# A change to a kernel

A Trainium2 kernel in raw Bass. Each change is traced through the code before it is run; then its result is given, and at the end why.

## The inputs

From the reference program:

~~~python
kernel_name = 'mk_adaln_attn_ffn_d1_seqx_r8_6647e6'
~~~

The reference program's inputs, by name, type and shape:

~~~text
x: float32 [4, 256, 128]
fside_Bx1x1024x16_0: float32 [4, 1, 128, 16]
cond_1024: float32 [4, 128]
L0_cond_W: float32 [128, 128]
L0_cond_fc_bias: float32 [128]
L0_attn_Wq: float32 [128, 1024]
L0_attn_Wkv: float32 [128, 2048]
L0_attn_Wo: float32 [1024, 128]
L0_attn_bo: float32 [128]
L0_attn_rel_emb: float32 [129, 64]
L0_cond2_W_z: float32 [128, 128]
L0_cond2_U_z: float32 [128, 128]
L0_cond2_C_z: float32 [128, 128]
L0_cond2_b_z: float32 [128]
L0_cond2_W_r: float32 [128, 128]
L0_cond2_U_r: float32 [128, 128]
L0_cond2_C_r: float32 [128, 128]
L0_cond2_b_r: float32 [128]
L0_cond2_W: float32 [128, 128]
L0_cond2_U: float32 [128, 128]
L0_cond2_C: float32 [128, 128]
L0_cond2_b: float32 [128]
L0_ffn_gate_w: float32 [8, 128]
L0_ffn_w_gate: float32 [8, 64, 128]
L0_ffn_w_up: float32 [8, 64, 128]
L0_ffn_w_down: float32 [8, 128, 64]
~~~

## The kernel

This version passes the check below. Parts that the changes do not touch are left out, as marked.

~~~python
from contextlib import ExitStack
import concourse.bass as bass
from concourse import mybir
F32 = mybir.dt.float32
F16 = mybir.dt.float16
BF16 = mybir.dt.bfloat16
U32 = mybir.dt.uint32
ALU = mybir.AluOpType
ACT = mybir.ActivationFunctionType
B, T, D = 4, 256, 128
RANK = 16
HEADS, DH = 16, 64
PAIRS = HEADS // 2
INNER = HEADS * DH
POS = 64
RELS = 2 * POS + 1
SCALE = DH ** -0.5
EXPERTS, HID = 8, 64
LOWEST = 3.0e38
SPLIT = 4096.0
CT = 32
CHUNKS = T // CT
ROWS = CT * B
UNITS = CHUNKS * 4 * B
QUADS = UNITS // 4
EW = T + CT - 1
PITCH = EW + 1
E_RING, SKEW_RING, POS_RING, Q_RING, Z_RING = 3, 4, 12, 8, 3
LEAD = 22
PREP_LEAD = 32
PROJ_LAG = 17
WIDE = 60
FILLER = 512
TILES = B * T // 128
JOBS = (("q", 0, 0), ("q", 1, 1), ("rel", 0, 2), ("k", 0, 3), ("k", 1, 0), ("A", 0, 1), ("A", 1, 2), ("R", 0, 7), ("R", 1, 6),
        ("A", 2, 3), ("A", 3, 0), ("R", 2, 5), ("R", 3, 2), ("R", 4, 7), ("R", 5, 6),
        ("v", 0, 3), ("v", 1, 0), ("y", 0, 5), ("y", 1, 2), ("B", 0, 7), ("B", 1, 6), ("B", 2, 3), ("B", 3, 0))
SLOW_AT, FAST_AT, FAST_STEP = 190, 222, 5
FAST_PE = {0: (0, 1), 1: (2, 3), 2: (4, 5), 3: (6, 7), 4: (8,), 10: (19,), 11: (21,), 12: (23, 24), 13: (25, 27), 14: (28,)}
FAST_DVE = {1: (2,), 2: (4, 6), 3: (8,), 4: (11,), 6: (15,), 10: (17,)}
FAST_ACT = {2: (6,), 4: (10,), 5: (14,), 11: (22,), 12: (26,), 15: (30,)}
LAST_DVE = {1: (2,), 2: (4, 6), 3: (8,), 4: (10, 12), 6: (14, 16), 10: (18, 20)}
FAST_LEN = 16
F_BANKS = ((6, 7), (2, 3), (4, 5))
GM_WHOLE, AH_WHOLE = range(1, TILES - 1), range(1, TILES - 2)
def build(nc, x, side, cond, w_cond, fc_bias, wq, wkv, wo, bo, rel,
          w_z, u_z, c_z, b_z, w_r, u_r, c_r, b_r, w_c, u_c, c_c, b_c,
          gate_w, w_gate, w_up, w_down, out):
    with ExitStack() as ctx:
        def sb(name, shape, dt=F32):
            return ctx.enter_context(nc.sbuf_tensor(name, shape, dt))
        def sem(name):
            return ctx.enter_context(nc.semaphore(name))
        bank = [ctx.enter_context(nc.psum_tensor(f"bank{i}", [128, 512], F32)) for i in range(8)]
        skew = nc.dram_tensor("skew", (SKEW_RING, 128, 4, PITCH), F32, kind="Internal").ap()
        ident = sb("ident", [128, 128])
        flip = sb("flip", [128, 128])
        iota = sb("iota", [128, EXPERTS])
        zeros = sb("zeros", [128, 512], F16)
        x_nat = sb("x_nat", [128, B * T // 128, D])
        f_nat = sb("f_nat", [128, B, RANK])
        cond_nat = sb("cond_nat", [B, D])
        w_nat = sb("w_nat", [128, D])
# ... lines 64 to 85 left out
        wvT = sb("wvT", [128, PAIRS, D])
        qk = sb("qk", [128, HEADS, D])
        qr = sb("qr", [128, HEADS, RELS])
        vo = sb("vo", [128, HEADS, D])
        far = sb("far", [128, CHUNKS, HEADS])
# ... lines 91 to 107 left out
        trz = sb("trz", [128, 2, 2, B])
        st = {n: sb(n, [128, 2, WIDE if dt == F16 else B], dt) for n, dt in (
            ("hh", F32), ("q8", F32), ("b1", F16), ("b8", F32), ("b2", F16), ("z8", F32), ("g8", F32))}
        h0 = sb("h0", [128, 1, B])
# ... lines 112 to 128 left out
        ld = {n: sem(f"ld_{n}") for n in ("x", "cond", "rel", "wq", "wkv", "wo", "gru", "ffn")}
        consts, zeros_ok = sem("consts"), sem("zeros_ok")
        setup_pe, setup_act, setup_dve = sem("setup_pe"), sem("setup_act"), sem("setup_dve")
        job_pe, job_act, job_dve = sem("job_pe"), sem("job_act"), sem("job_dve")
        yc_ok, far_done, far_ok = sem("yc_ok"), sem("far_done"), sem("far_ok")
        vb_done, vb_ok, u_self, u_ok = sem("vb_done"), sem("vb_ok"), sem("u_self"), sem("u_ok")
        pr_done, fill_ok, fill_act = sem("pr_done"), sem("fill_ok"), sem("fill_act")
        e_act, e_dve, q_act, q_dve = sem("e_act"), sem("e_dve"), sem("q_act"), sem("q_dve")
        e_stored = [sem(f"e_stored{i}") for i in range(SKEW_RING)]
        pos_in = [sem(f"pos_in{i}") for i in range(POS_RING)]
# ... lines 139 to 149 left out
        gm_ok, th_ok, sg_ok, ah_ok, aT_ok, y_ok = (sem(n) for n in ("gm_ok", "th_ok", "sg_ok", "ah_ok", "aT_ok", "y_ok"))
# ... lines 151 to 153 left out
        yc2 = yc[:, :, :, :].rearrange("p c b t -> p c (b t)")
# ... lines 155 to 159 left out
        def job_heads(kind, a):
            if kind == "R":
                return [a % 2 + 2 * h for h in range(3 * (a // 2), min(PAIRS, 3 * (a // 2) + 3))]
            return [a % 2 + 2 * h for h in range(4 * (a // 2), 4 * (a // 2) + 4)]
        def job_move(copy, kind, a, src):
            if kind in ("q", "k", "v"):
                return copy({"q": wqT, "k": wkT, "v": wvT}[kind][:, 4 * a:4 * a + 4, :].rearrange("p u d -> p (u d)"), src[:, :])
            if kind == "rel":
                return copy(relT[:, 0:2 * POS], src[:, 0:2 * POS])
            if kind == "y":
                return copy(y_nat[:, 4 * a:4 * a + 4, :].rearrange("p u d -> p (u d)"), src[:, :])
            heads = job_heads(kind, a)
            n = RELS if kind == "R" else D
            return copy({"A": qk, "R": qr, "B": vo}[kind][:, heads[0]:heads[-1] + 1:2, :],
                        src[:, 0:n * len(heads)].rearrange("p (h d) -> p h d", d=n))
        def x_bank(duo):
            return bank[1] if duo < PREP_LEAD // 2 and duo % 2 else bank[4]
        def window(q):
            c0 = q // 4 * CT
            return max(0, c0 - CT), max(0, CT - c0), min(2 * POS, EW + CT - c0)
        def e_move(copy, duo):
            q, h = duo // 2, 2 * (duo % 2)
            at, k0, k1 = window(q)
            return copy(e_sb[:, q % E_RING, h:h + 2, at:at + k1 - k0],
                        x_bank(duo)[:, 0:256].rearrange("p (h k) -> p h k", h=2)[:, :, k0:k1])
        def fill_left(copy, q, h0_, h1):
            left = window(q)[0]
            return copy(e_sb[:, q % E_RING, h0_:h1, 0:left],
                        far[:, q // 4, 4 * (q % 4) + h0_:4 * (q % 4) + h1].unsqueeze(2).broadcast_to([128, h1 - h0_, left]))
        def fill_right(copy, q):
            right = EW - window(q)[0] - window(q)[2] + window(q)[1]
            return copy(e_sb[:, q % E_RING, :, EW - right:EW],
                        e_sb[:, q % E_RING, :, EW - right - 1:EW - right].broadcast_to([128, 4, right]))
        def q_move(copy, duo):
            q, h = duo // 2, 2 * (duo % 2)
            return copy(qp3[:, q % Q_RING, :, h:h + 2], x_bank(duo)[:, 256:512].rearrange("p (h n) -> p n h", h=2))
        def tiles_at(t, of):
            if SLOW_AT <= t < SLOW_AT + CT and not (of is FAST_DVE and t - SLOW_AT in (11, 15, 17)):
                yield 0, t - SLOW_AT
            for tau in range(1, TILES):
                step = t - (T if tau == TILES - 1 else FAST_AT + FAST_STEP * (tau - 1))
                for k in of.get(step, ()):
                    yield tau, k
        def upto(tau, half, whole):
            before = sum(1 if i in whole else 2 for i in range(tau))
            return before + (1 if tau in whole else half + 1)
        def f_bank(tau, j):
            return bank[F_BANKS[tau % 3][j]]
        def seed(copy, c, gate):
            return copy(pre(gate, c, 0, 128).rearrange("p (t b) -> p t b", b=B), vbias[:, gate:gate + 1, :].broadcast_to([128, CT, B]))
        def by_act(duo):
            return duo // 2 + 1 if duo < PREP_LEAD // 2 else duo + 1 - PREP_LEAD // 4
        def by_dve(duo):
            return min((duo + 1) // 2, PREP_LEAD // 4)
        def s_bank(n):
            return bank[7] if n < LEAD and n % 2 else bank[2]
        def t_bank(n):
            return bank[0] if n < LEAD - 1 and n % 2 else bank[3]
        def z_part(n):
            return bank[6][:, 256:384] if n < LEAD - 2 else bank[3][:, 256:384]
        def pre(gate, c, k, n=B):
            at = (256 if gate == 2 else 0) + c % 2 * 128 + k * B
            return bank[0 if gate == 0 else 1][:, at:at + n]
        @block.sync
        def _(sp):
# ... lines 225 to 237 left out
            def load_ffn():
                sp.dma_start(gate_nat[:, :], gate_w).then_inc(ld["ffn"], 16)
                for j, w_ in enumerate((w_gate, w_up)):
                    sp.dma_start(ffn_nat[:, j, :].rearrange("p (a d) -> p a d", a=4),
                                 w_.rearrange("e n d -> (e n) d").rearrange("(a p) d -> p a d", p=128)).then_inc(ld["ffn"], 16)
                sp.dma_start(ffn_nat[:, 2, :].rearrange("p (e n) -> p e n", e=EXPERTS),
                             w_down.rearrange("e d n -> d e n")).then_inc(ld["ffn"], 16)
            def skew_quad(q):
                sp.wait_ge(e_act, by_act(2 * q + 1))
                sp.wait_ge(e_dve, by_dve(2 * q + 1))
                sp.wait_ge(fill_ok, min(q + 1, PREP_LEAD // 4))
                if q >= PREP_LEAD // 4:
                    sp.wait_ge(fill_act, 2 * (q - PREP_LEAD // 4) + 2)
                for n in range(4 * (q - SKEW_RING), 4 * (q - SKEW_RING) + 4):
                    if n >= 0:
                        sp.wait_ge(pos_in[n % POS_RING], 16 * (n // POS_RING + 1))
                sp.dma_start(skew[q % SKEW_RING, :, :, 0:EW], e_sb[:, q % E_RING, :, 0:EW]).then_inc(e_stored[q % SKEW_RING], 16)
            def unskew_unit(n):
                q, b = n // 4, n % 4
                if b == 0:
                    sp.wait_ge(e_stored[q % SKEW_RING], 16 * (q // SKEW_RING + 1))
                if n >= POS_RING:
                    sp.wait_ge(s_ready, n - POS_RING + 1)
                src = skew[q % SKEW_RING]
                src = bass.AP(tensor=src.tensor, offset=src.offset + b * CT * 4 * PITCH + CT - 1,
                              ap=[[4 * PITCH - 1, CT], [PITCH, 4], [1, T]])
                sp.dma_start(pos[:, n % POS_RING, :], src).then_inc(pos_in[n % POS_RING], 16)
            def store(tau):
                sp.wait_ge(y_ok, tau + 1)
                sp.dma_start(out[:, tau * CT:(tau + 1) * CT, :].rearrange("b t d -> t b d"), y_out[:, :]).then_inc(stored, 16)
            for q in range(QUADS):
                skew_quad(q)
                for b in range(4):
                    unskew_unit(4 * q + b)
                if q == 4:
                    load_ffn()
            for tau in range(TILES):
                store(tau)
            sp.wait_ge(stored, 16 * TILES)
        @block.gpsimd
        def _(pool):
            pool.memset(ident[:, :], 0.0).then_inc(consts, 1)
            pool.memset(flip[:, :], 0.0).then_inc(consts, 1)
            pool.wait_ge(consts, 2)
            pool.affine_select(out=ident[:, :], in_=ident[:, :], compare_op=ALU.not_equal, fill=1.0,
                               base=0, pattern=[[-1, 128]], channel_multiplier=1).then_inc(consts, 1)
            pool.affine_select(out=flip[:, :], in_=flip[:, :], compare_op=ALU.not_equal, fill=1.0,
                               base=-127, pattern=[[1, 128]], channel_multiplier=1).then_inc(consts, 1)
            for e in range(EXPERTS):
                pool.memset(iota[:, e:e + 1], float(e))
            pool.memset(zeros[:, :], 0.0).then_inc(zeros_ok, 1)
            pool.wait_ge(setup_act, 6)
            for c in range(CHUNKS):
                pool.tensor_copy(yc[:, c, :, :], yT[:, :].rearrange("p (b t) -> p b t", b=B)[:, :, c * CT:(c + 1) * CT]).then_inc(yc_ok, 1)
            def fill(q):
                if q >= E_RING:
                    pool.wait_ge(e_stored[(q - E_RING) % SKEW_RING], 16 * ((q - E_RING) // SKEW_RING + 1))
                pool.wait_ge(e_act, by_act(2 * q + 1))
                pool.wait_ge(e_dve, by_dve(2 * q + 1))
                fill_right(pool.tensor_copy, q).then_inc(fill_ok, 1)
            for q in range(4):
                fill(q)
            pool.wait_ge(ld["gru"], 208)
            pool.tensor_copy(parts[:, 0, :], wu[:, 0, :]).then_inc(u_self, 1)
            pool.wait_ge(u_self, 1)
            pool.tensor_tensor(up32[:, :], wu[:, 0, :], parts[:, 0, :], ALU.subtract).then_inc(u_self, 1)
            pool.wait_ge(u_self, 2)
            pool.tensor_copy(parts[:, 1, :], up32[:, :]).then_inc(u_self, 1)
            pool.wait_ge(u_self, 3)
            pool.tensor_tensor(parts[:, 2, :], up32[:, :], parts[:, 1, :], ALU.subtract).then_inc(u_self, 1)
            for j in range(2):
                pool.tensor_scalar(u32[:, j, :], wu[:, j, :], 0.5 / SPLIT, None, ALU.mult).then_inc(u_ok, 1)
            pool.tensor_scalar(uc[:, :], wu[:, 2, :], 0.25 / SPLIT, None, ALU.mult).then_inc(u_ok, 1)
            pool.wait_ge(u_self, 4)
            pool.tensor_scalar(uw[:, :, :], parts[:, :, :], -0.25 / SPLIT, None, ALU.mult).then_inc(u_ok, 1)
            for q in range(4, PREP_LEAD // 4):
                fill(q)
        @block.tensor
        def _(pe):
            def mm(o, w_, x_, start=True, stop=True):
                return pe.matmul(o, w_, x_, start=start, stop=stop, skip_group_check=True)
            def free(j):
                at_bank = JOBS[j][2]
                for last in range(j):
                    if JOBS[last][2] == at_bank and last % 2 == 0:
                        pe.wait_ge(job_act, last // 2 + 1)
                    elif JOBS[last][2] == at_bank:
                        pe.wait_ge(job_dve, last // 2 + 1)
            def job(j):
                kind, a, at_bank = JOBS[j]
                o = bank[at_bank]
                free(j)
                if kind in ("q", "k", "v"):
                    w_ = wq_sb if kind == "q" else wkv_sb
                    at = (4 * a + (PAIRS if kind == "v" else 0)) * 128
                    for i in range(4):
                        ins = pe.transpose(o[:, i * 128:(i + 1) * 128], w_[:, at + i * 128:at + (i + 1) * 128], ident[:, :])
                elif kind == "rel":
                    ins = pe.transpose(o[:, 0:128], rel_nat[:, :, :].rearrange("p a d -> p (a d)"), flip[:, :])
                else:
                    for i in range(4):
                        ins = pe.transpose(o[:, i * 128:(i + 1) * 128], yT[:, (4 * a + i) * 128:(4 * a + i + 1) * 128], ident[:, :])
                ins.then_inc(job_pe, 1)
            def both_halves(j):
                kind, a, _ = JOBS[j]
                free(j)
                free(j + 1)
                heads = job_heads(kind, a)
                for i, even in enumerate(heads):
                    for e in range(2):
                        h, o, half = even + e, bank[JOBS[j + e][2]], slice(e * DH, e * DH + DH)
                        if kind == "A":
                            ins = mm(o[:, i * D:(i + 1) * D], wqT[half, h // 2, :], wkT[half, h // 2, :])
                        elif kind == "R":
                            ins = mm(o[:, i * RELS:(i + 1) * RELS], wqT[half, h // 2, :], relT[half, :])
                        else:
                            ins = mm(o[:, i * D:(i + 1) * D], wvT[half, h // 2, :], wo_sb[half, h // 2, :])
                        if i == len(heads) - 1:
                            ins.then_inc(job_pe, 1)
            pe.wait_ge(consts, 4)
            pe.wait_ge(ld["x"], 16)
            for s in range(2):
                for k in range(4):
                    ins = pe.transpose(bank[s][:, k * 128:(k + 1) * 128], x_nat[:, s * 4 + k, :], ident[:, :])
                ins.then_inc(setup_pe, 1)
            pe.wait_ge(ld["cond"], 64)
            pe.transpose(bank[2][:, 0:128], w_nat[:, :], ident[:, :])
            pe.transpose(bank[2][:, 128:128 + B], cond_nat[:, :], ident[0:B, 0:B]).then_inc(setup_pe, 1)
            for b in range(B):
                ins = pe.transpose(bank[3][0:RANK, b * 128:(b + 1) * 128], f_nat[:, b, :], ident[:, :])
            ins.then_inc(setup_pe, 1)
            pe.wait_ge(ld["wq"], 16)
            pe.wait_ge(setup_dve, 1)
            job(0)
            pe.wait_ge(setup_act, 2)
            for b in range(B):
                ins = mm(bank[5][:, b * 128:(b + 1) * 128], fT[:, b, :], fT[:, b, :])
            ins.then_inc(setup_pe, 1)
            pe.wait_ge(setup_dve, 2)
# ... lines 377 to 380 left out
            for b in range(B):
                mm(bank[7 - b][:, 0:T], mix[:, b, :], xT[:, b * T:(b + 1) * T]).then_inc(setup_pe, 1)
            pe.wait_ge(ld["wkv"], 16)
            job(3)
            job(4)
            pe.wait_ge(job_act, 3)
            pe.wait_ge(job_dve, 2)
            def prep(m):
                c, h, duo, e = m // HEADS, m % HEADS, m // 2, m % 2
                if e == 0:
                    before = duo - 2 if duo <= PREP_LEAD // 2 else duo - 1
                    if before >= 0 and (before % 2 == 0 or before >= PREP_LEAD // 2):
                        pe.wait_ge(e_act, by_act(before))
                        pe.wait_ge(q_act, by_act(before))
                    elif before >= 0:
                        pe.wait_ge(e_dve, by_dve(before))
                        pe.wait_ge(q_dve, by_dve(before))
                    if h == 0:
                        pe.wait_ge(yc_ok, c + 1)
                o = x_bank(duo)
                _, k0, k1 = window(m // 4)
                mm(o[:, e * 128 + k0:e * 128 + k1], yc2[:, c, :], qr[:, h, k0:k1])
                ins = mm(o[:, 256 + e * 128:256 + (e + 1) * 128], qk[:, h, :], yc2[:, c, :])
                if e == 1:
                    ins.then_inc(pr_done, 1)
            def scores(n):
                q, b = n // 4, n % 4
                pe.wait_ge(q_act, by_act(2 * q + 1))
                pe.wait_ge(q_dve, by_dve(2 * q + 1))
                if n >= 2:
                    pe.wait_ge(s_ready, n - 1 if n <= LEAD else n)
                mm(s_bank(n)[:, 0:T], qp2[:, q % Q_RING, b, :], yT[:, b * T:(b + 1) * T]).then_inc(s_done, 1)
            def transposes(n):
                pe.wait_ge(pn_ok, n + 1)
                if n < LEAD - 1 and n >= 2:
                    pe.wait_ge(pt_ok, n - 1)
                if n >= LEAD - 1:
                    pe.wait_ge(z_ok, n)
                for r in range(2):
                    ins = pe.transpose(t_bank(n)[:, r * 128:(r + 1) * 128], p_sb[:, n % 2, r * 128:(r + 1) * 128], ident[:, :])
                ins.then_inc(t_done, 1)
            def values(n):
                b = n % 4
                pe.wait_ge(pt_ok, n + 1)
                if n >= 1:
                    pe.wait_ge(z_ok, n)
                for r in range(2):
                    ins = mm(z_part(n), y_nat[:, 2 * b + r, :], pt_sb[:, n % 2, r * 128:(r + 1) * 128], start=(r == 0), stop=(r == 1))
                ins.then_inc(v_done, 1)
            def project(m):
                q, h = m // 4, m % HEADS
                if m % 4 == 0:
                    pe.wait_ge(z_ok, m + 4)
                if h == 0 and m:
                    pe.wait_ge(x1_ready, m // HEADS)
                mm(bank[5][:, 0:128], vo[:, h, :], z2[:, q % Z_RING, m % 4, :], start=(h == 0), stop=(h == HEADS - 1)).then_inc(pj_done, 1)
            both_halves(5)
            pe.wait_ge(setup_act, 4)
# ... lines 439 to 462 left out
            both_halves(21)
            for m in range(12, HEADS):
                prep(m)
            pe.wait_ge(yc_ok, CHUNKS)
            pe.wait_ge(job_act, 11)
            pe.wait_ge(job_dve, 9)
            for c in range(2, CHUNKS):
                ins = mm(bank[6][:, c * HEADS:(c + 1) * HEADS], yc2[:, c, :], qr[:, :, 2 * POS])
            ins.then_inc(far_done, 1)
            pe.wait_ge(ld["gru"], 208)
            for k in range(3):
                ins = mm(bank[5][:, 4 * k:4 * k + 4], wc[:, k, :], condT[:, :])
            ins.then_inc(vb_done, 1)
            pe.wait_ge(job_act, 12)
            pe.wait_ge(job_dve, 11)
            pe.wait_ge(far_ok, 1)
            for n in range(LEAD):
                if n == LEAD - 1:
                    pe.wait_ge(zeros_ok, 1)
                    pe.wait_ge(u_ok, 4)
                    pe.wait_ge(pt_ok, LEAD - 2)
                    pe.wait_ge(e_dve, PREP_LEAD // 4)
                    pe.wait_ge(q_dve, PREP_LEAD // 4)
                    for k in range(2):
                        ins = mm(bank[k][:, :], uw[:, 0, :], zeros[:, :])
                    ins.then_inc(bits_set, 1)
                scores(n)
                if n < PREP_LEAD - HEADS:
                    prep(HEADS + n)
                if n >= 2:
                    values(n - 2)
                if n >= 1:
                    transposes(n - 1)
                if n == 6:
                    pe.wait_ge(vb_ok, 1)
                if n >= 6:
                    project(n - 6)
            def filler(t=0):
                tau, free = (t - FAST_AT) // FAST_STEP, bank[4]
                if tau >= 1:
                    pe.wait_ge(gm_ok, upto(tau, 1, GM_WHOLE))
                    free = f_bank(tau, 0)
                mm(free[:, 0:FILLER], uw[:, 0, :], zeros[:, 0:FILLER])
            def gate_input(c, gate):
                mm(pre(gate, c, 0, 128), wx[:, gate, :], x1f[:, c * 128:(c + 1) * 128], start=False)
            pe.wait_ge(e_act, PREP_LEAD // 4)
            pe.wait_ge(q_act, PREP_LEAD // 4)
            for k in range(4):
                filler()
            pe.wait_ge(x1_ready, 1)
            pe.wait_ge(seed_ok, 1)
            pe.wait_ge(gru_init, 1)
            gate_input(0, 0)
            def weights(t):
                if t in (1, 3, 5, 7, 13, 15):
                    i = (1, 3, 5, 7, 13, 15).index(t)
                    j, half = i // 2, i % 2
                    if i == 0:
                        pe.wait_ge(ld["ffn"], 64)
                        pe.wait_ge(z_ok, LEAD - 2)
                        pe.wait_ge(s_ready, LEAD)
                    if i == 4:
                        pe.wait_ge(w_ok, 2)
                    for k in range(2 * half, 2 * half + 2):
                        ins = pe.transpose(bank[6 + j % 2][:, k * 128:(k + 1) * 128], ffn_nat[:, j, k * 128:(k + 1) * 128], ident[:, :])
                    ins.then_inc(w_done, 1)
                if t == 17:
                    pe.wait_ge(w_ok, 4)
                    pe.transpose(bank[7][:, 0:EXPERTS], gate_nat[:, :], ident[0:EXPERTS, 0:EXPERTS]).then_inc(w_done, 1)
            def tile_stage(tau, k):
                rows = slice(tau * 128, (tau + 1) * 128)
                f1, f2 = f_bank(tau, 0), f_bank(tau, 1)
                if k == 0:
                    pe.wait_ge(w_ok, 7)
                    pe.wait_ge(d8_ok, (tau + 1) * CT + 1)
                    if tau == 1:
                        pe.wait_ge(z_ok, UNITS)
                        pe.wait_ge(s_ready, UNITS)
                    if tau == 2:
                        pe.wait_ge(x1_ready, CHUNKS)
                    if tau >= 3:
                        pe.wait_ge(y_ok, tau - 2)
                    mm(f2[:, 0:EXPERTS], hf[:, rows], gateT[:, :]).then_inc(lg_done, 1)
                if 1 <= k < 5:
                    q = k - 1
                    if q == 0 and tau >= 3:
                        pe.wait_ge(aT_ok, 2 * tau - 4)
                    ins = mm(f1[:, q * 128:(q + 1) * 128], hf[:, rows], ffnT[:, 0, q * 128:(q + 1) * 128])
                    if q == 3:
                        ins.then_inc(g_done, 1)
                if 5 <= k < 9:
                    q = k - 5
                    if q == 0:
                        pe.wait_ge(lg_ok, tau + 1)
                    ins = mm(f2[:, q * 128:(q + 1) * 128], hf[:, rows], ffnT[:, 1, q * 128:(q + 1) * 128])
                    if q == 3:
                        ins.then_inc(u_done, 1)
                if k in (19, 21):
                    half = (k - 19) // 2
                    pe.wait_ge(ah_ok, upto(tau, half, AH_WHOLE))
                    for q in range(2 * half, 2 * half + 2):
                        ins = pe.transpose(f1[:, q * 128:(q + 1) * 128], sg[:, tau % 2, 2 * q:2 * q + 2, :].rearrange("p e n -> p (e n)"), ident[:, :])
                    ins.then_inc(at_done, 1)
                if k == 23:
                    pe.wait_ge(ah_ok, upto(tau, 1, AH_WHOLE))
                    mm(f2[:, 0:D], x1f[:, rows], ident[:, :], stop=False)
                if k in (24, 25, 27, 28):
                    q = (24, 25, 27, 28).index(k)
                    pe.wait_ge(aT_ok, 2 * tau + 1 + q // 2)
                    ins = mm(f2[:, 0:D], aT[:, q, :], ffnT[:, 2, q * 128:(q + 1) * 128], start=False, stop=(q == 3))
                    if q == 3:
                        ins.then_inc(y_done, 1)
            def between(t):
                s, late = (t - 1) // 2, list(tiles_at(t - 1, FAST_PE))[2:] if t > FAST_AT else []
                if t % 2 == 1 and LEAD + s < UNITS:
                    scores(LEAD + s)
                elif t and t % 2 == 0 and PREP_LEAD + s < UNITS:
                    prep(PREP_LEAD + s)
                elif t and not late:
                    if t % 2 == 0 and s == UNITS - PREP_LEAD:
                        pe.wait_ge(e_act, by_act(UNITS // 2 - 1))
                        pe.wait_ge(q_act, by_act(UNITS // 2 - 1))
                    filler(t)
                for tau, k in late:
                    tile_stage(tau, k)
            def beside(t):
                s, there = t // 2, 0
                if t % 2 == 0 and LEAD + s - 2 < UNITS:
                    values(LEAD + s - 2)
                    there += 2
                if t % 2 == 1:
                    if LEAD + s - 1 < UNITS:
                        transposes(LEAD + s - 1)
                        there += 1
                    if s == 0:
                        project(PROJ_LAG - 1)
                    if PROJ_LAG + s < UNITS:
                        project(PROJ_LAG + s)
                        there += 1
                if t < CT:
                    weights(t)
                for tau, k in list(tiles_at(t, FAST_PE))[:2]:
                    tile_stage(tau, k)
                    there += 1
                for _ in range(2 - there):
                    filler(t)
            for t in range(T):
                c, k = divmod(t, CT)
                now, before = t % 2, 1 - t % 2
                d8 = hist[:, t - 1:t, :] if t else h0[:, :, :]
                if k == CT - 1 and c + 1 < CHUNKS:
                    pe.wait_ge(x1_ready, c + 2)
                    pe.wait_ge(seed_ok, c + 2)
                    gate_input(c + 1, 0)
                between(t)
                pe.wait_ge(b1_ok, t + 1)
                for j in range(3):
                    mm(pre(0, c, k, WIDE), uw[:, j, :], st["b1"][:, before, :], start=False)
                pe.wait_ge(b2_ok, t + 1)
                for j in range(2):
                    mm(pre(0, c, k, WIDE), uw[:, j, :], st["b2"][:, before, :], start=False)
                pe.wait_ge(g8_ok, t + 1)
                mm(pre(0, c, k), u32[:, 0, :], st["g8"][:, before, :], start=False).then_inc(r_pre, 1)
                if k == CT - 1 and c + 1 < CHUNKS:
                    gate_input(c + 1, 1)
                if t == 0:
                    gate_input(c, 1)
                if k == 0:
                    gate_input(c, 2)
                pe.wait_ge(d8_ok, t + 1)
                mm(pre(1, c, k), u32[:, 1, :], d8, start=False).then_inc(z_pre, 1)
                beside(t)
                pe.wait_ge(q8_ok, t + 1)
                pe.wait_ge(tz_ok, t + 1)
                mm(pre(2, c, k), uc[:, :], st["q8"][:, now, :], start=False).then_inc(c_pre, 1)
            for t in range(T, T + FAST_LEN):
                for tau, k in tiles_at(t, FAST_PE):
                    tile_stage(tau, k)
        @block.scalar
        def _(act):
            act.dma_start(w_nat[:, :], w_cond).then_inc(ld["cond"], 16)
            act.dma_start(cond_nat[:, :], cond).then_inc(ld["cond"], 16)
            act.dma_start(cols[:, 0:1], col(fc_bias)).then_inc(ld["cond"], 16)
            act.dma_start(wq_sb[:, :], wq).then_inc(ld["wq"], 16)
            act.dma_start(wkv_sb[:, :], wkv).then_inc(ld["wkv"], 16)
            cp = lambda o, i: act.activation(o, i, ACT.Copy)
            def job(j):
                kind, a, at_bank = JOBS[j]
                act.wait_ge(job_pe, j + 1)
                job_move(cp, kind, a, bank[at_bank]).then_inc(job_act, 1)
            act.wait_ge(consts, 4)
            act.activation(act_pad[:, :], ident[:, 0:1], ACT.Gelu)
            act.wait_ge(setup_pe, 3)
            cp(wT[:, :], bank[2][:, 0:128]).then_inc(setup_act, 1)
# ... lines 657 to 665 left out
            def move_e(duo):
                q = duo // 2
                act.wait_ge(pr_done, duo + 1)
                if q >= E_RING:
                    act.wait_ge(e_stored[(q - E_RING) % SKEW_RING], 16 * ((q - E_RING) // SKEW_RING + 1))
                e_move(cp, duo).then_inc(e_act, 1)
            def move_q(duo):
                q = duo // 2
                act.wait_ge(pr_done, duo + 1)
                if q >= Q_RING:
                    act.wait_ge(s_done, 4 * (q - Q_RING) + 4)
                q_move(cp, duo).then_inc(q_act, 1)
            def fill(q, second):
                if not second:
                    act.wait_ge(e_stored[(q - E_RING) % SKEW_RING], 16 * ((q - E_RING) // SKEW_RING + 1))
                act.wait_ge(far_ok, 1)
                if window(q)[2] + window(q)[0] - window(q)[1] >= EW:
                    ins = fill_left(cp, q, 2 if second else 0, 4 if second else 2)
                elif second:
                    act.wait_ge(e_act, by_act(2 * q + 1))
                    ins = fill_right(cp, q)
                else:
                    ins = fill_left(cp, q, 0, 4)
                ins.then_inc(fill_act, 1)
            def exps(n):
                act.wait_ge(s_ready, n + 1)
                if n >= 2:
                    act.wait_ge(t_done, n - 1)
                act.activation(p_sb[:, n % 2, :], s_sb[:, n % 2, :], ACT.Exp, bias=nmax[:, n % 8:n % 8 + 1], scale=-1.0,
                               accum_out=rsum[:, n % 8:n % 8 + 1]).then_inc(p_ready, 1)
            def move_pt(n):
                act.wait_ge(t_done, n + 1)
                act.wait_ge(v_done, n - 1)
                cp(pt_sb[:, n % 2, :], t_bank(n)[:, 0:T]).then_inc(pt_ok, 1)
            def move_z(n):
                q, b = n // 4, n % 4
                act.wait_ge(v_done, n + 1)
                if b == 0 and q >= Z_RING:
                    act.wait_ge(pj_done, 4 * (q - Z_RING) + 4)
                cp(z_sb[:, q % Z_RING, :, b, :], z_part(n).rearrange("p (t h) -> p h t", h=4)).then_inc(z_ok, 1)
            def move_eq(duo):
                move_e(duo)
                move_q(duo)
# ... lines 709 to 721 left out
            for n in range(LEAD):
                exps(n)
                if n < PREP_LEAD - HEADS and n % 4 == 1:
                    move_e((HEADS + n) // 2)
                    move_q((HEADS + n) // 2)
# ... lines 727 to 732 left out
            ins.then_inc(seed_ok, 1)
            def tile_stage(tau, k):
                if k == 6:
                    act.wait_ge(top_ok, tau + 1)
                    act.activation(rw[:, tau % 3:tau % 3 + 1], top[:, tau % 3, 0:1], ACT.Tanh, scale=0.5).then_inc(rwt_ok, 1)
                if k in (10, 14):
                    half = (k - 10) // 4
                    act.wait_ge(gm_ok, upto(tau, half, GM_WHOLE))
                    if tau:
                        act.wait_ge(sg_ok, upto(tau - 1, 1, GM_WHOLE))
                    act.activation(th[:, 4 * half:4 * half + 4, :], gm[:, 4 * half:4 * half + 4, :], ACT.Tanh, scale=0.5).then_inc(th_ok, 1)
                if k in (22, 26):
                    half = (k - 22) // 4
                    act.wait_ge(at_done, 2 * tau + half + 1)
                    act.wait_ge(y_done, tau)
                    if half == 0:
                        act.wait_ge(at_done, 2 * tau + 2)
                    cp(aT[:, 2 * half:2 * half + 2, :].rearrange("p a n -> p (a n)"),
                       f_bank(tau, 0)[:, half * 256:(half + 1) * 256]).then_inc(aT_ok, 1)
                if k == 30:
                    act.wait_ge(y_done, tau + 1)
                    if tau:
                        act.wait_ge(stored, 16 * tau)
                    cp(y_out[:, :], f_bank(tau, 1)[:, 0:D]).then_inc(y_ok, 1)
            for t in range(T):
                (s, odd), (c, k) = divmod(t, 2), divmod(t, CT)
                if t and not odd and LEAD + s - 1 < UNITS:
                    exps(LEAD + s - 1)
                if odd:
                    if LEAD + s - 2 < UNITS:
                        move_z(LEAD + s - 2)
                    if s and s % 2 == 0 and PREP_LEAD + s - 1 < UNITS:
                        move_q((PREP_LEAD + s - 1) // 2)
                    if s % 4 == 3 and PREP_LEAD + s < UNITS:
                        fill((PREP_LEAD + s) // 4, False)
                    if s % 4 == 1 and PREP_LEAD // 4 < (PREP_LEAD + s) // 4 <= QUADS:
                        fill((PREP_LEAD + s) // 4 - 1, True)
                now = t % 2
                act.wait_ge(r_pre, t + 1)
                act.activation(trz[:, now, 0, :], pre(0, c, k), ACT.Tanh, scale=0.5).then_inc(tr_ok, 1)
                act.wait_ge(z_pre, t + 1)
                act.activation(trz[:, now, 1, :], pre(1, c, k), ACT.Tanh, scale=0.5).then_inc(tz_ok, 1)
                if odd and LEAD + s - 1 < UNITS:
                    move_pt(LEAD + s - 1)
                if not odd and s and s % 2 == 0 and PREP_LEAD + s - 1 < UNITS:
                    move_e((PREP_LEAD + s - 1) // 2)
                for tau, k_ in tiles_at(t, FAST_ACT):
                    tile_stage(tau, k_)
                act.wait_ge(c_pre, t + 1)
                act.activation(st["hh"][:, now, :], pre(2, c, k), ACT.Tanh).then_inc(hh_ok, 1)
            for t in range(T, T + FAST_LEN):
                for tau, k in tiles_at(t, FAST_ACT):
                    tile_stage(tau, k)
        @block.vector
        def _(dve):
            cp = dve.tensor_copy
            stt = dve.scalar_tensor_tensor
            def job(j):
                kind, a, at_bank = JOBS[j]
                dve.wait_ge(job_pe, j + 1)
                job_move(cp, kind, a, bank[at_bank]).then_inc(job_dve, 1)
            dve.wait_ge(setup_pe, 1)
            cp(xT[:, 0:512], bank[0][:, :]).then_inc(setup_dve, 1)
            dve.wait_ge(setup_pe, 3)
            cp(xT[:, 512:1024], bank[1][:, :])
            dve.wait_ge(setup_act, 1)
            cp(condT[:, :], bank[2][:, 128:128 + B]).then_inc(setup_dve, 1)
            dve.wait_ge(setup_dve, 2)
            dve.tensor_scalar(ybias[:, :], condT[:, :], cols[:, 0:1], None, ALU.add).then_inc(setup_dve, 1)
            dve.wait_ge(setup_pe, 5)
            for b in range(B):
                ins = stt(mix[:, b, :], bank[5][:, b * 128:(b + 1) * 128], 1.0 / (D * RANK), wT[:, :], ALU.mult, ALU.add)
            ins.then_inc(setup_dve, 2)
            job(1)
            for n, ok in (("b1", b1_ok), ("b2", b2_ok), ("g8", g8_ok)):
                dve.memset(st[n][:, :, :], 0.0).then_inc(ok, 1)
            dve.memset(h0[:, :, :], 0.0).then_inc(d8_ok, 1)
            dve.memset(pad[:, :], 0.0).then_inc(gru_init, 1)
            def move_eq(duo):
                q = duo // 2
                dve.wait_ge(pr_done, duo + 1)
                if q >= E_RING:
                    dve.wait_ge(e_stored[(q - E_RING) % SKEW_RING], 16 * ((q - E_RING) // SKEW_RING + 1))
                e_move(cp, duo).then_inc(e_dve, 1)
                q_move(cp, duo).then_inc(q_dve, 1)
            def sums(n):
                dve.wait_ge(s_done, n + 1)
                dve.wait_ge(pos_in[n % POS_RING], 16 * (n // POS_RING + 1))
                if n >= 2:
                    dve.wait_ge(p_ready, n - 1)
                dve.memset(pad[:, n % 2:n % 2 + 1], 0.0)
                dve.tensor_tensor_reduce(out=s_sb[:, n % 2, :], in0=s_bank(n)[:, 0:T], in1=pos[:, n % POS_RING, :], scale=-SCALE,
                                         scalar=LOWEST, op0=ALU.add, op1=ALU.min, accum_out=nmax[:, n % 8:n % 8 + 1]).then_inc(s_ready, 1)
            def normalize(n):
                dve.wait_ge(p_ready, n + 1)
                dve.reciprocal(rinv[:, n % 8:n % 8 + 1], rsum[:, n % 8:n % 8 + 1]).then_inc(rinv_ok, 1)
                dve.wait_ge(rinv_ok, n + 1)
                dve.tensor_scalar(p_sb[:, n % 2, :], p_sb[:, n % 2, :], rinv[:, n % 8:n % 8 + 1], None, ALU.mult).then_inc(pn_ok, 1)
            def move_pt(n):
                dve.wait_ge(t_done, n + 1)
                if n >= 2:
                    dve.wait_ge(v_done, n - 1)
                cp(pt_sb[:, n % 2, :], t_bank(n)[:, 0:T]).then_inc(pt_ok, 1)
            def residual(c):
                dve.wait_ge(pj_done, (c + 1) * HEADS)
                dve.wait_ge(ld["gru"], 208)
                stt(x1T[:, c * CT:(c + 1) * CT, :].rearrange("p t b -> p b t"), bank[5][:, 0:128].rearrange("p (b t) -> p b t", b=B),
                    cols[:, 1:2], xT[:, :].rearrange("p (b t) -> p b t", b=B)[:, :, c * CT:(c + 1) * CT],
                    ALU.add, ALU.add).then_inc(x1_ready, 1)
            def seed_r(c):
                return seed(cp, c, 0)
            def seed_zc(c):
                seed(cp, c, 1)
                return seed(cp, c, 2)
# ... lines 847 to 858 left out
            for k in range(3):
                ins = dve.tensor_scalar(vbias[:, k, :], bank[5][:, 4 * k:4 * k + 4], cols[:, 2 + k:3 + k], None, ALU.add)
            ins.then_inc(vb_ok, 1)
            for n in range(LEAD):
# ... lines 863 to 865 left out
                if n >= 1:
                    move_pt(n - 1)
                if n < PREP_LEAD - HEADS and n % 4 == 3:
                    move_eq((HEADS + n) // 2)
            residual(0)
            def weights(t):
                if t in (4, 6, 8, 10, 16, 18):
                    i = (4, 6, 8, 10, 16, 18).index(t)
                    j, half = i // 2, i % 2
                    part = slice(half * 256, half * 256 + 256)
                    dve.wait_ge(w_done, i + 1 + (1 - half))
                    dve.tensor_scalar(ffnT[:, j, part], bank[6 + j % 2][:, part], 0.5 if j == 2 else 0.5 / SPLIT, None, ALU.mult).then_inc(w_ok, 1)
                if t == 20:
                    dve.wait_ge(w_done, 7)
                    dve.tensor_scalar(gateT[:, :], bank[7][:, 0:EXPERTS], 0.5 / SPLIT, None, ALU.mult).then_inc(w_ok, 1)
            def tile_stage(tau, k):
                at = tau % 3
                f1, f2 = (f_bank(tau, j)[:, :].rearrange("p (e n) -> p e n", e=EXPERTS) for j in range(2))
                if k == 2:
                    dve.wait_ge(lg_done, tau + 1)
                    cp(lg[:, at, :], f_bank(tau, 1)[:, 0:EXPERTS]).then_inc(lg_ok, 1)
                if k == 4:
                    dve.wait_ge(lg_ok, tau + 1)
                    dve.memset(pad[:, 2:3], 0.0)
                    dve.max(top[:, at, :], lg[:, at, :]).then_inc(top_ok, 1)
                if k == 6:
                    dve.wait_ge(top_ok, tau + 1)
                    dve.memset(pad[:, 2:3], 0.0)
                    dve.max_index(idx[:, at, :], top[:, at, :], lg[:, at, :]).then_inc(idx_ok, 1)
                if k == 8:
                    dve.wait_ge(idx_ok, tau + 1)
                    cp(idxf[:, at:at + 1], idx[:, at, 0:1])
                    dve.wait_ge(rwt_ok, tau + 1)
                    dve.tensor_scalar(rw2[:, at:at + 1], rw[:, at:at + 1], 0.5, 0.5, ALU.mult, ALU.add).then_inc(idxf_ok, 1)
                    dve.wait_ge(idxf_ok, tau + 1)
                    dve.tensor_scalar(mask[:, at, :], iota[:, :], idxf[:, at:at + 1], rw2[:, at:at + 1], ALU.is_equal, ALU.mult).then_inc(mask_ok, 1)
                if k in (10, 11, 12):
                    part = slice(0, 8) if k == 11 else slice(2 * k - 20, 2 * k - 16)
                    n = part.stop - part.start
                    dve.wait_ge(mask_ok, tau + 1)
                    dve.wait_ge(g_done, tau + 1)
                    dve.tensor_tensor(gm[:, part, :], f1[:, part, :], mask[:, at, part].unsqueeze(2).broadcast_to([128, n, HID]),
                                      ALU.mult).then_inc(gm_ok, 1)
                if k in (14, 15, 16):
                    part = slice(0, 8) if k == 15 else slice(2 * k - 28, 2 * k - 24)
                    dve.wait_ge(th_ok, 2 * tau + part.stop // 4)
                    if tau >= 2:
                        dve.wait_ge(at_done, 2 * tau - 2)
                    stt(sg[:, tau % 2, part, :], th[:, part, :], 1.0, gm[:, part, :], ALU.add, ALU.mult).then_inc(sg_ok, 1)
                if k in (17, 18, 20):
                    part = slice(0, 8) if k == 17 else slice(2 * k - 36, 2 * k - 32)
                    dve.wait_ge(u_done, tau + 1)
                    dve.wait_ge(sg_ok, upto(tau, part.stop // 4 - 1, GM_WHOLE))
                    stt(sg[:, tau % 2, part, :], f2[:, part, :], rw2[:, at:at + 1], sg[:, tau % 2, part, :], ALU.mult,
                        ALU.mult).then_inc(ah_ok, 1)
# ... lines 921 to 962 left out
_INS = ['x', 'fside_Bx1x1024x16_0', 'cond_1024', 'L0_cond_W', 'L0_cond_fc_bias', 'L0_attn_Wq', 'L0_attn_Wkv', 'L0_attn_Wo',
# ... lines 964 to 966 left out
def kernel(**inputs):
# ... lines 968 to 973 left out
    for name in _INS:
        a = _np.ascontiguousarray(inputs[name])
        arrays[f"in_{name}"] = a
        args.append(nc.dram_tensor(f"in_{name}", a.shape, _mybir.dt.from_np(a.dtype), kind="ExternalInput").ap())
    out = nc.dram_tensor("out", (B, T, D), _mybir.dt.float32, kind="ExternalOutput").ap()
# ... lines 979 to 982 left out
~~~

## The check

Each version is built for the chip and then run in the instruction-level simulator with its race detector on. The run must end, and the outputs must be finite and agree with the reference within bounds. A version can fail by a data race, a semaphore race, a deadlock, NaN or inf, wrong values, a read of memory that it has not written, or a refusal by the build. The simulator fills memory that was never written with NaN and refuses most reads of bytes that still belong to an earlier tile.

## Change 1, to the kernel above

~~~diff
--- before.py
+++ after.py
@@ -35,7 +35,7 @@
 JOBS = (("q", 0, 0), ("q", 1, 1), ("rel", 0, 2), ("k", 0, 3), ("k", 1, 0), ("A", 0, 1), ("A", 1, 2), ("R", 0, 7), ("R", 1, 6),
         ("A", 2, 3), ("A", 3, 0), ("R", 2, 5), ("R", 3, 2), ("R", 4, 7), ("R", 5, 6),
         ("v", 0, 3), ("v", 1, 0), ("y", 0, 5), ("y", 1, 2), ("B", 0, 7), ("B", 1, 6), ("B", 2, 3), ("B", 3, 0))
-SLOW_AT, FAST_AT, FAST_STEP = 190, 222, 5
+SLOW_AT, FAST_AT, FAST_STEP = 186, 217, 5
 FAST_PE = {0: (0, 1), 1: (2, 3), 2: (4, 5), 3: (6, 7), 4: (8,), 10: (19,), 11: (21,), 12: (23, 24), 13: (25, 27), 14: (28,)}
 FAST_DVE = {1: (2,), 2: (4, 6), 3: (8,), 4: (11,), 6: (15,), 10: (17,)}
 FAST_ACT = {2: (6,), 4: (10,), 5: (14,), 11: (22,), 12: (26,), 15: (30,)}
@@ -265,11 +265,15 @@
             def store(tau):
                 sp.wait_ge(y_ok, tau + 1)
                 sp.dma_start(out[:, tau * CT:(tau + 1) * CT, :].rearrange("b t d -> t b d"), y_out[:, :]).then_inc(stored, 16)
+            skew_quad(0)
             for q in range(QUADS):
-                skew_quad(q)
+                if 0 < q < QUADS - 1:
+                    skew_quad(q + 1)
                 for b in range(4):
                     unskew_unit(4 * q + b)
-                if q == 4:
+                if q == 0:
+                    skew_quad(1)
+                if q == 5:
                     load_ffn()
             for tau in range(TILES):
                 store(tau)
@@ -285,7 +289,6 @@
                                base=-127, pattern=[[1, 128]], channel_multiplier=1).then_inc(consts, 1)
             for e in range(EXPERTS):
                 pool.memset(iota[:, e:e + 1], float(e))
-            pool.memset(zeros[:, :], 0.0).then_inc(zeros_ok, 1)
             pool.wait_ge(setup_act, 6)
             for c in range(CHUNKS):
                 pool.tensor_copy(yc[:, c, :, :], yT[:, :].rearrange("p (b t) -> p b t", b=B)[:, :, c * CT:(c + 1) * CT]).then_inc(yc_ok, 1)
@@ -354,6 +357,9 @@
                             ins = mm(o[:, i * D:(i + 1) * D], wvT[half, h // 2, :], wo_sb[half, h // 2, :])
                         if i == len(heads) - 1:
                             ins.then_inc(job_pe, 1)
+            pe.wait_ge(zeros_ok, 1)
+            for k in range(9):
+                mm(bank[4][:, :], zeros[:, 0:128], zeros[:, :])
             pe.wait_ge(consts, 4)
             pe.wait_ge(ld["x"], 16)
             for s in range(2):
@@ -399,9 +405,11 @@
                         pe.wait_ge(yc_ok, c + 1)
                 o = x_bank(duo)
                 _, k0, k1 = window(m // 4)
-                mm(o[:, e * 128 + k0:e * 128 + k1], yc2[:, c, :], qr[:, h, k0:k1])
-                ins = mm(o[:, 256 + e * 128:256 + (e + 1) * 128], qk[:, h, :], yc2[:, c, :])
-                if e == 1:
+                if e == 0:
+                    mm(o[:, 0:256].rearrange("p (h k) -> p h k", h=2)[:, :, k0:k1], yc2[:, c, :], qr[:, h:h + 2, k0:k1])
+                else:
+                    for j in range(2):
+                        ins = mm(o[:, 256 + j * 128:256 + (j + 1) * 128], qk[:, h - 1 + j, :], yc2[:, c, :])
                     ins.then_inc(pr_done, 1)
             def scores(n):
                 q, b = n // 4, n % 4
@@ -478,7 +486,6 @@
             pe.wait_ge(far_ok, 1)
             for n in range(LEAD):
                 if n == LEAD - 1:
-                    pe.wait_ge(zeros_ok, 1)
                     pe.wait_ge(u_ok, 4)
                     pe.wait_ge(pt_ok, LEAD - 2)
                     pe.wait_ge(e_dve, PREP_LEAD // 4)
@@ -573,18 +580,23 @@
                     if q == 3:
                         ins.then_inc(y_done, 1)
             def between(t):
-                s, late = (t - 1) // 2, list(tiles_at(t - 1, FAST_PE))[2:] if t > FAST_AT else []
+                s, there = (t - 1) // 2, 0
                 if t % 2 == 1 and LEAD + s < UNITS:
                     scores(LEAD + s)
+                    there += 2
                 elif t and t % 2 == 0 and PREP_LEAD + s < UNITS:
                     prep(PREP_LEAD + s)
-                elif t and not late:
-                    if t % 2 == 0 and s == UNITS - PREP_LEAD:
-                        pe.wait_ge(e_act, by_act(UNITS // 2 - 1))
-                        pe.wait_ge(q_act, by_act(UNITS // 2 - 1))
-                    filler(t)
-                for tau, k in late:
-                    tile_stage(tau, k)
+                    there += 2
+                if t % 2 == 0 and s == UNITS - PREP_LEAD:
+                    pe.wait_ge(e_act, by_act(UNITS // 2 - 1))
+                    pe.wait_ge(q_act, by_act(UNITS // 2 - 1))
+                if t > FAST_AT:
+                    for tau, k in list(tiles_at(t - 1, FAST_PE))[1:]:
+                        tile_stage(tau, k)
+                        there += 1
+                if t:
+                    for _ in range(2 - there):
+                        filler(t)
             def beside(t):
                 s, there = t // 2, 0
                 if t % 2 == 0 and LEAD + s - 2 < UNITS:
@@ -601,10 +613,11 @@
                         there += 1
                 if t < CT:
                     weights(t)
-                for tau, k in list(tiles_at(t, FAST_PE))[:2]:
+                late = t >= FAST_AT
+                for tau, k in list(tiles_at(t, FAST_PE))[:1 if late else None]:
                     tile_stage(tau, k)
                     there += 1
-                for _ in range(2 - there):
+                for _ in range((1 if late else 2) - there):
                     filler(t)
             for t in range(T):
                 c, k = divmod(t, CT)
@@ -791,6 +804,7 @@
                 kind, a, at_bank = JOBS[j]
                 dve.wait_ge(job_pe, j + 1)
                 job_move(cp, kind, a, bank[at_bank]).then_inc(job_dve, 1)
+            dve.memset(zeros[:, :], 0.0).then_inc(zeros_ok, 1)
             dve.wait_ge(setup_pe, 1)
             cp(xT[:, 0:512], bank[0][:, :]).then_inc(setup_dve, 1)
             dve.wait_ge(setup_pe, 3)
~~~

### Trace

1. The diff, hunk by hunk.
- H1: `SLOW_AT, FAST_AT` go from 190, 222 to 186, 217. This moves every `tiles_at` step and the `tau` inside `filler`.
- H2: for 0 < q < QUADS - 1 sync issues `skew_quad(q + 1)` before the `unskew_unit` calls of quad q, and `load_ffn` moves to q == 5. Touches `skew`, `e_stored`, `pos_in`.
- H3, H4, H6 and H9: the memset of `zeros` and its `zeros_ok` move from gpsimd to the head of the vector stream; PE waits `zeros_ok` first and runs nine matmuls into bank 4; the later wait goes.
- H5: `prep` issues the `qr` product of two heads at e == 0 and both `qk` products at e == 1.
- H7: `between` counts `there`, runs `[1:]` of the previous step's stages, and fills to 2.
- H8: `beside` runs `[:1]` once t >= 217 and fills to 1.

2. `zeros`, first read. The writer is now `dve.memset(zeros[:, :], 0.0).then_inc(zeros_ok, 1)`, the first vector instruction shown, with no wait before it. PE does `pe.wait_ge(zeros_ok, 1)` before the nine matmuls. Operands are fp16 `[128,128]` and `[128,512]`, and the output is 512 fp32, one bank. The removed wait near LEAD - 1 lies later in the same PE stream, so the early one covers it. Bank 4's next writer is PE job 4, ("k", 1, 0) being bank 0 and ("A", 3, 0) bank 0, so bank 4 is first used by `x_bank` in `prep`, also PE. TensorE matmuls complete in program order by the Trainium skill's TensorE page. No fault here.

3. `prep`, banks. Does writing both heads at e == 0 overrun a reader? The bank-free waits on `e_act`/`q_act` (or the vector pair) stand in the e == 0 branch before any write, and both column halves are covered there. `pr_done` is raised on the last product at e == 1, after everything. The `qr` operand is `[128, 2, k1-k0]`, at most 256 columns, into the same strided shape. For the preparation phase, the waits that guard `qr` of head h + 1 partly lie in lines left out (439 to 462); no finding there.

4. Sync order. At q = 1: `skew_quad(2)`, then units 4 to 7. At q = 30: 0 < 30 < 31, so `skew_quad(31)`; at q = 31, none. Quads 0 and 1 come from the two explicit calls, so each quad is stored once. Does an early `skew_quad(q+1)` block something needed for its own input? In the main loop, quad q+1's last prep is m = 4q+7 = 32+s, so s = 4q-25, at t = 2s+2 = 8q-48. The second `fill` has s = 4q-23, at t = 8q-45. Score 4q has s = 4q-22, at t = 8q-43. The inputs come earlier than the consumer. The ring wait on `pos_in` concerns quad q-3, whose loads were already issued. No cycle appears.

5. Fillers into bank 4. While `prep` runs, could one strike live data? Scores run at odd t up to s = 105 (t = 211) and preps at even t up to s = 95 (t = 192), each setting `there` to 2. At t = 194, s = 96 = UNITS - PREP_LEAD, and the `e_act`/`q_act` waits come before the first filler. In `beside`, values (+2) or transposes plus project (1+1) fill the count through this range. Closed by that pair of waits.

6. Which bank and wait does `filler(t)` take late in the loop? The lines are `tau, free = (t - FAST_AT) // FAST_STEP, bank[4]` and `if tau >= 1: pe.wait_ge(gm_ok, upto(tau, 1, GM_WHOLE))`.
- t = 222: tau = 1, needs upto(1,1) = 2+1 = 3. Tile 1's product is vector stage k = 11 at step 4, t = 221. Satisfiable.
- t = 247: tau = 6, needs 2+5+1 = 8. Tile 6 starts at 217+25 = 242, step 4 is t = 246. Satisfiable.
- t = 252: tau = 35 // 5 = 7. `GM_WHOLE` is range(1, 7), so tile 7 is not whole: upto(7,1) = 2+6+2 = 10.
With the old 222 the largest value was (255-222)//5 = 6, so this value is new.

7. Who raises `gm_ok` to 10? Tiles 0 to 6 give 2+6 = 8. The other two come from tile 7, TILES - 1, whose step is `t - T`, so none of its stages run before t = 256. Its product waits `dve.wait_ge(g_done, tau + 1)`, that is 8, and the eighth `g_done` is issued by PE at k = 4 of tile 7, in the PE loop `range(T, T + FAST_LEN)`, behind the whole main loop on PE's own stream.

8. Is a filler really called with t in 252..255? At t = 252 in `between`: s = 125, LEAD + s and PREP_LEAD + s exceed 128, so `there` = 0. `tiles_at(251, FAST_PE)`: steps for tiles 1 to 6 are 34, 29, 24, 19, 14, 9; only tile 5 at step 14 gives (28,). Tile 0's window ended at 218. `[1:]` of that one-item list is empty, so `for _ in range(2 - there): filler(t)` runs two fillers. The first waits `gm_ok` >= 10 with at most 8 ever available. PE stops there, before the recurrence matmuls of t = 252.

9. A second place: t = 255. Tile 6 is at step 13, (25, 27). `beside` takes `[:1]`, k = 25. No `between(256)` exists, and the tail loop starts with `tiles_at(256)`, so k = 27 of tile 6 would never be issued, losing one accumulation for the `ffnT[:, 2, 256:384]` part. This would be wrong values, if PE reached it.

10. Weighing. The PE wait in `filler(252)` depends on a PE instruction later in the same in-order stream, on every schedule; the dropped k = 27 stands behind it. The moved memset, the reordered stores and the `prep` split hold as far as printed. The forecast is a hang: PE waits on `gm_ok` at t = 252, and the other engines then stall on `r_pre`.

Verdict before the run: it deadlocks (chance of passing: 3 in 100).

### Result

The version deadlocked.

~~~text
DeadlockException: Deadlock detected!
simulate(): machine quiescent with 33 timeline(s) still parked — deadlock:
  core 0 I-10009: parked on SemWait { wait: SyncWait { sync_type: semaphore, id: 161, ant_name: Some("r_pre"), wait_mode: sem_ge_imm, wait_value: Some(253), wait_reg: None }, receive_overhead_ns: 8 }
  core 0 I-15359: parked on SemWait { wait: SyncWait { sync_type: semaphore, id: 164, ant_name: Some("tr_ok"), wait_mode: sem_ge_imm, wait_value: Some(253), wait_reg: None }, receive_overhead_ns: 11 }
  core 0 I-15464: parked on SemWait { wait: SyncWait { sync_type: semaphore, id: 96, ant_name: Some("barrier_Pool_Activation_PE_DVE_SP_gather"), wait_mode: sem_ge_imm, wait_value: Some(4), wait_reg: None }, receive_overhead_ns: 8 }
  core 0 I-628: parked on SemWait { wait: SyncWait { sync_type: semaphore, id: 192, ant_name: Some("y_ok"), wait_mode: sem_ge_imm, wait_value: Some(6), wait_reg: None }, receive_overhead_ns: 0 }
  core 0 I-6771: parked on SemWait { wait: SyncWait { sync_type: semaphore, id: 187, ant_name: Some("gm_ok"), wait_mode: sem_ge_imm, wait_value: Some(10), wait_reg: None }, receive_overhead_ns: 29 }
[cut]
~~~

## Trying a fix

Steps 6 to 8 name it: PE's `gm_ok` wait for 10 is `filler(252)`; the `r_pre` and `tr_ok` waits for 253 follow from it. Step 9 finds the lost k = 27. The same earlier start likely makes tile 6's `ah_ok` whole, so `AH_WHOLE` is stale.

~~~diff
--- before.py
+++ after.py
@@ -43,5 +43,5 @@
 FAST_LEN = 16
 F_BANKS = ((6, 7), (2, 3), (4, 5))
-GM_WHOLE, AH_WHOLE = range(1, TILES - 1), range(1, TILES - 2)
+GM_WHOLE, AH_WHOLE = range(1, TILES - 1), range(1, TILES - 1)
 def build(nc, x, side, cond, w_cond, fc_bias, wq, wkv, wo, bo, rel,
           w_z, u_z, c_z, b_z, w_r, u_r, c_r, b_r, w_c, u_c, c_c, b_c,
@@ -508,5 +508,8 @@
                 tau, free = (t - FAST_AT) // FAST_STEP, bank[4]
                 if tau >= 1:
-                    pe.wait_ge(gm_ok, upto(tau, 1, GM_WHOLE))
+                    if tau < TILES - 1:
+                        pe.wait_ge(gm_ok, upto(tau, 1, GM_WHOLE))
+                    else:
+                        pe.wait_ge(aT_ok, 2 * tau - 4)
                     free = f_bank(tau, 0)
                 mm(free[:, 0:FILLER], uw[:, 0, :], zeros[:, 0:FILLER])
@@ -614,5 +617,5 @@
                 if t < CT:
                     weights(t)
-                late = t >= FAST_AT
+                late = FAST_AT <= t < T - 1
                 for tau, k in list(tiles_at(t, FAST_PE))[:1 if late else None]:
                     tile_stage(tau, k)
~~~

For tau 7 the filler takes bank 2, free once tile 4's copies bring `aT_ok` to 10. Step 255 issues both k = 25 and 27. Tile 6's vector step 10 falls at t = 252, where `FAST_DVE` gives one k = 17 increment, so its transposes need 8, not 9. The vector loops are left out; if they still split tile 6, the new counts would be too low and race. That is the main risk. Chance of passing: 85 in 100.

The patched version passed the check.

The run confirms that the three edits together end the deadlock with right values; none was tested alone, and the patched version was not run on a chip. The patch cures the fault: the fillers, the earlier start and the moved stages stay, and the new `aT_ok` wait orders bank 2 after its last reader. The `AH_WHOLE` edit guessed at the left-out vector loops; the pass fits that guess but does not show those lines.

## Why change 1 failed

The rule is that a wait cannot be met by work behind it in the same stream, nor by work on another engine that itself waits for such work; it comes from the code and the message. Here the vector engine raises `gm_ok`, but tile 7's product waits for a `g_done` that PE issues behind its own wait. Before the change the filler's quotient reached at most (255 - 222) // 5 = 6, which protected the same lines. A chip would hang too: the semaphore could never reach the value. This is not run on a chip.

The second fault has its own rule: a count that a wait expects must follow the table that makes the increments. Tile 6's step 10 was t = 257, after the main loop, where `LAST_DVE` likely raised `ah_ok` in two halves. Now it is t = 252, where `FAST_DVE` likely raises it once. With the old `AH_WHOLE`, k = 21 at t = 253 would ask for 2 + 5 + 2 = 9 with 2 + 6 = 8 raised, and the ninth belongs to tile 7, behind PE again. This rests partly on left-out vector loops.

The trace in hindsight. The forecast of a hang was right. Steps 6 to 8 decided it: the value that the filler asks for, the count available, and the filler at t = 252.

Step 1 is false in "This moves every `tiles_at` step": the step of tile 7 is `t - T`, which the hunk does not move.

Step 2 is false in "Bank 4's next writer is PE job 4", since that job writes bank 0, and in "bank 4 is first used by `x_bank` in `prep`": `mm(bank[7 - b][:, 0:T]` writes bank 4 at b = 3, in setup. That writer is also PE, so the step's conclusion stands.

Step 10 is false in "the other engines then stall on `r_pre`": of the printed lines one waits `r_pre`; others wait `tr_ok`, `y_ok` and a barrier.

Step 3 rested partly on left-out lines. The wait of store 5 on `y_ok` shows sync left its skew loop, settling step 4. Step 9's dropped k = 27 stands in the code and was not run; the patched version issues it in `beside` at t = 255. The trace did not check `AH_WHOLE` against the earlier start.

To carry over. When a start step of a schedule is moved, recompute over the loop's trips, the last one included, every index and every expected count derived from it, and check that each semaphore value then waited for is raised by work that neither stands behind that wait in the same stream nor depends, through another engine, on work that does.
